# A change to a kernel

A Trainium2 kernel in raw Bass. Each change is traced through the code before it is run; then its result is given, and at the end why.

## The kernel

This version passes the check below. Parts that the changes do not touch are left out, as marked.

~~~python
import concourse.bass as bass
from concourse import mybir
from contextlib import ExitStack
def macaron_block_kernel(nc, x, ln_gamma, ln_beta, w_qkv, w_out, b_out, w_gate, w_up, w_down, out):
    fp32, fp32r, bf16, i32 = mybir.dt.float32, mybir.dt.float32r, mybir.dt.bfloat16, mybir.dt.int32
    ALU, ACT, AX = mybir.AluOpType, mybir.ActivationFunctionType, mybir.AxisListType
    P = 128
    BATCH, SEQ, D = x.shape
    assert D == P
    QT = SEQ // P
    INNER = w_out.shape[1]
    DH = 64
    HEADS = INNER // DH
    PAIRS = HEADS // 2
    HID = w_gate.shape[0]
    HJ = HID // P
    assert HJ == 3
    SCALE_INT8 = 1.0 / 127.0
    SM_SCALE = DH ** -0.5
    EPS = 1e-5
    MASKED = -3.0e38
    WJ = 3 * HJ
    NPREP = 13
    POFF = [0, P, 3 * P, 6 * P]
    PCOLS = 10 * P
    TOFF = [P, 5 * P, 8 * P, 10 * P]
    TCOLS = 11 * P
    TGROUPS = [(P, [(0, q) for q in range(4)]),
# ... lines 29 to 33 left out
    with ctx:
        def sb(name, shape, dt=fp32):
            return ctx.enter_context(nc.sbuf_tensor(name, shape, dt))
        def sem(name):
            return ctx.enter_context(nc.semaphore(name))
# ... lines 39 to 42 left out
        minus_half = sb("minus_half", [P, QT])
        gamma = sb("gamma", [P, 1])
        beta = sb("beta", [P, 1])
        bout = sb("bout", [P, 1])
# ... lines 47 to 58 left out
        xa_hi = sb("xa_hi", [P, BATCH * SEQ], fp32r)
        xa_lo = sb("xa_lo", [P, BATCH * SEQ], fp32r)
        KINDS = ("ffn", "attn")
        VAR_EPS = {"ffn": (1.0, EPS), "attn": (1.0 + EPS, EPS * EPS)}
# ... lines 63 to 68 left out
        xn = {k: sb(f"xn_{k}", [P, QT, D]) for k in KINDS}
        xT_hi = sb("xT_hi", [P, SEQ], fp32r)
# ... lines 71 to 73 left out
        h_hi = sb("h_hi", [P, HJ, SEQ], fp32r)
        h_lo = sb("h_lo", [P, HJ, SEQ], fp32r)
        yT = sb("yT", [P, SEQ])
        xa_f = sb("xa_f", [P, SEQ])
        m_st = sb("m_st", [P, 2, 2 * P], fp32r)
        xv = sb("xv", [P, 2, SEQ], fp32r)
        xq = [xT_hi, xT_lo]
# ... lines 81 to 90 left out
        pt_hi = [sb(f"pt_hi{h}", [P, TCOLS], fp32r) for h in range(2)]
        pt_lo = [sb(f"pt_lo{h}", [P, TCOLS], fp32r) for h in range(2)]
        bank = [ctx.enter_context(nc.psum_tensor(f"bank{i}", [P, SEQ], fp32)) for i in range(8)]
        b_xT, b_g, b_u, b_d, b_back, b_xa = bank[0], bank[1:3], bank[3:5], bank[5], bank[6], bank[7]
        b_s01, b_s2, b_s3 = bank[0], bank[1], bank[2]
        b_t = [bank[3], bank[4]]
        b_x = [bank[5], bank[6]]
        b_y = bank[7]
        SBANK = {3: (b_s3, lambda h: 0), 2: (b_s2, lambda h: 0), 1: (b_s01, lambda h: 2 * P), 0: (b_s01, lambda h: h * P)}
        S_ORDER = [(0, 3), (0, 2), (0, 0), (1, 3), (1, 2), (1, 1)]
        E_ORDER = [(0, 3), (0, 2), (0, 1), (0, 0), (1, 0), (1, 3), (1, 2), (1, 1)]
        NS, NE = len(S_ORDER), len(E_ORDER)
        def s_count(n, h, q):
            return NS * n + S_ORDER.index((0, 0) if (h, q) in ((0, 1), (1, 0)) else (h, q)) + 1
        def e_count(n, h, q):
            return NE * n + E_ORDER.index((h, q)) + 1
        s_ld_ffn, s_ld_x0, s_ld_x = sem("ld_ffn"), sem("ld_x0"), sem("ld_x")
        s_ld_attn, s_ld_vec = sem("ld_attn"), sem("ld_vectors")
        s_ident, s_mask, s_zero = sem("ident_ready"), sem("mask_ready"), sem("zeros_ready")
        s_wf = sem("ffn_w_scaled")
        s_pp, s_ph, s_pl = sem("prep_product"), sem("prep_hi"), sem("prep_lo")
# ... lines 112 to 115 left out
        s_xn = {k: sem(f"normed_{k}") for k in KINDS}
        s_nmr = {k: sem(f"minus_mean_rstd_{k}") for k in KINDS}
        s_xT, s_xh, s_xl = sem("xT_psum"), sem("xT_hi"), sem("xT_lo")
        s_gate, s_up, s_silu, s_h = sem("gate"), sem("up"), sem("silu"), sem("h")
        s_hh, s_hl, s_hl1 = sem("h_hi"), sem("h_lo_0_2"), sem("h_lo_1")
        s_dn, s_yT = sem("down"), sem("ffn_yT")
        s_bk, s_x1 = sem("ffn_back"), sem("ffn_added")
        s_xaT, s_xaf, s_xah, s_xal = sem("xa_psum"), sem("xa_f"), sem("xa_hi"), sem("xa_lo")
# ... lines 124 to 126 left out
        s_T, s_phi, s_plo, s_pv = sem("probsT"), sem("pt_hi"), sem("pt_lo"), sem("pv")
        s_y, s_yb, s_fin = sem("attn_yT"), sem("attn_back"), sem("attn_added")
# ... lines 129 to 134 left out
        def seq_slice(t, b):
            return t[:, bass.ds(b * SEQ, SEQ)]
        def tiles(b):
            return xres[:, bass.ds(b * QT, QT), :]
        def attention_loop(eng, pair):
            pair(0, 0, 0, tail=False)
            with eng.Fori(0, BATCH - 1) as b:
                with eng.Fori(0, PAIRS // 2 - 1) as j:
                    pair(1, b, b * PAIRS + 2 * j + 1)
                    pair(0, b, b * PAIRS + 2 * j + 2)
                pair(1, b, b * PAIRS + (PAIRS - 1))
                pair(0, b + 1, b * PAIRS + PAIRS, done=b)
            with eng.Fori(0, PAIRS // 2 - 1) as j:
                pair(1, BATCH - 1, 2 * j + (1 + (BATCH - 1) * PAIRS))
                pair(0, BATCH - 1, 2 * j + (2 + (BATCH - 1) * PAIRS))
            pair(1, BATCH - 1, BATCH * PAIRS - 1, nxt=False)
        def ffn_phase(step, eng, m0, tail_steps):
            attn = tail_steps is not None
            last = BATCH - 1
            step(0, m0, prev=False, prev2=False, attn=attn)
            if attn:
# ... lines 156 to 160 left out
            step(last, m0 + last, nxt=False, nxt2=False, prev2=attn, attn=attn)
            step(last + 1, m0 + last + 1, cur=False, nxt=False, nxt2=False, prev2=attn, attn=attn)
            if attn:
                tail_steps[0]()
                step(last + 2, m0 + last + 2, cur=False, nxt=False, nxt2=False, prev=False)
                tail_steps[1]()
        block = ctx.enter_context(nc.Block())
        @block.sync
        def _(sp):
            sp.dma_start(xres[:, 0:QT, :], x_v[:, 0:QT, :]).then_inc(s_ld_x0, 16)
            wi = wffn_i[:, :].rearrange("p (w d) -> p w d", d=P)
            sp.dma_start(wi[:, 0:HJ, :], w_gate.rearrange("(j p) d -> p j d", p=P)).then_inc(s_ld_ffn, 16)
            sp.dma_start(wffn_i[:, 2 * HID:3 * HID], w_down).then_inc(s_ld_ffn, 16)
            sp.dma_start(xres[:, QT:, :], x_v[:, QT:, :]).then_inc(s_ld_x, 16)
            sp.dma_start(wqkv_sb[:, :, :], w_qkv.rearrange("(r p) d -> p r d", p=P)).then_inc(s_ld_attn, 16)
            sp.dma_start(wo_sb[:, :], w_out).then_inc(s_ld_attn, 16)
            sp.wait_ge(s_pl, NPREP - 2)
            sp.wait_ge(s_xal, BATCH)
            def stage_m(j, n):
                if not isinstance(n, int):
                    sp.wait_ge(s_t, 2 * n)
                sp.dma_start(m_st[:, 0, :].bitcast(fp32), m_hi[:, bass.ds(j * 2 * P, 2 * P)].bitcast(fp32)).then_inc(s_mst, 16)
                sp.dma_start(m_st[:, 1, :].bitcast(fp32), m_lo[:, bass.ds(j * 2 * P, 2 * P)].bitcast(fp32)).then_inc(s_mst, 16)
            def stage_x(b):
                if not isinstance(b, int):
                    sp.wait_ge(s_u, 2 * PAIRS * b)
                sp.dma_start(xv[:, 0, :].bitcast(fp32), seq_slice(xa_hi, b).bitcast(fp32)).then_inc(s_xv, 16)
                sp.dma_start(xv[:, 1, :].bitcast(fp32), seq_slice(xa_lo, b).bitcast(fp32)).then_inc(s_xv, 16)
                if not isinstance(b, int):
                    sp.wait_ge(s_s, NS * PAIRS * b)
                sp.dma_start(xq[0][:, :].bitcast(fp32), seq_slice(xa_hi, b).bitcast(fp32)).then_inc(s_xq, 16)
                sp.dma_start(xq[1][:, :].bitcast(fp32), seq_slice(xa_lo, b).bitcast(fp32)).then_inc(s_xq, 16)
            stage_m(0, 0)
            stage_x(0)
            with sp.Fori(1, PAIRS) as j:
                stage_m(j, j)
            with sp.Fori(1, BATCH) as b:
                stage_m(0, b * PAIRS)
                stage_x(b)
                with sp.Fori(1, PAIRS) as j:
# ... lines 201 to 206 left out
        def _(pool):
# ... lines 208 to 224 left out
            def factors(k, i):
                pool.wait_ge(s_ve[k], i + 1)
                pool.tensor_tensor(rstd[k][:, :], vareps[k][:, :], minus_half[:, :], ALU.pow).then_inc(s_rs[k], 1)
                pool.wait_ge(s_rs[k], i + 1)
                pool.tensor_tensor(nmr[k][:, :], negmean[k][:, :], rstd[k][:, :], ALU.mult).then_inc(s_nmr[k], 1)
            def ffn_step(c, m, cur=True, nxt=True, nxt2=True, prev=True, prev2=True, attn=True):
                if nxt2:
                    pool.wait_ge(s_xn["ffn"], m + 2)
                    factors("ffn", m + 2)
                if cur:
                    pool.wait_ge(s_hh, HJ * m + 2)
                    pool.tensor_tensor(h_lo[:, 1, :], h_f[:, 1, :], h_hi[:, 1, :].bitcast(fp32),
                                       ALU.subtract).then_inc(s_hl1, 1)
                if prev and attn:
                    if prev2:
                        pool.wait_ge(s_xn["attn"], c - 1)
                    factors("attn", c - 1)
                if prev2:
                    pool.wait_ge(s_xah, c - 1)
                    pool.tensor_tensor(seq_slice(xa_lo, c - 2), xa_f[:, :], seq_slice(xa_hi, c - 2).bitcast(fp32),
                                       ALU.subtract).then_inc(s_xal, 1)
            def nothing():
                pass
            factors("ffn", 0)
            pool.wait_ge(s_xn["ffn"], 1)
            factors("ffn", 1)
            ffn_phase(ffn_step, pool, 0, (nothing, nothing))
            def normalise(n, h, q):
                cols = prob[h][:, POFF[q]:POFF[q] + P * (q + 1)]
                pool.wait_ge(s_rc, e_count(n, h, q))
                pool.sem_inc(s_held, 1)
                pool.tensor_scalar(cols, cols, rrec[:, h, q:q + 1], 1.0, ALU.mult, ALU.mult).then_inc(s_nrm, 1)
            with pool.Fori(0, BATCH * PAIRS) as n:
                for h, q in E_ORDER:
                    normalise(n, h, q)
            factors("ffn", BATCH)
            pool.wait_ge(s_xn["ffn"], BATCH + 1)
            factors("ffn", BATCH + 1)
            ffn_phase(ffn_step, pool, BATCH, None)
        @block.scalar
        def _(act):
# ... lines 266 to 274 left out
            def tile_of(chunk):
                return lambda t: xres[:, bass.ds(chunk * QT + t, 1), :].rearrange("p a d -> p (a d)")
            def norm(k, i, src):
                act.wait_ge(s_nmr[k], i + 1)
                for t in range(QT):
                    last = act.activation(xn[k][:, t, :], src(t), ACT.Identity, bias=nmr[k][:, t:t + 1],
                                          scale=rstd[k][:, t:t + 1])
                last.then_inc(s_xn[k], 1)
            def ffn_step(c, m, cur=True, nxt=True, nxt2=True, prev=True, prev2=True, attn=True):
                def hidden(j):
                    act.wait_ge(s_gate, HJ * m + (j + 1))
                    act.activation(silu_g[:, j % 2, :], b_g[j % 2][:, :], ACT.Silu).then_inc(s_silu, 1)
                def hidden_hi(j):
                    act.wait_ge(s_h, HJ * m + (j + 1))
                    act.activation(h_hi[:, j, :], h_f[:, j % 2, :], ACT.Copy).then_inc(s_hh, 1)
                if cur:
                    hidden(0)
                if prev:
                    act.wait_ge(s_dn, m)
                    act.activation(yT[:, :], b_d[:, :], ACT.Copy).then_inc(s_yT, 1)
                if cur:
                    hidden_hi(0)
                    hidden(1)
                if prev2:
                    if not isinstance(c, int) or c > 2:
                        act.wait_ge(s_xaT, c - 2)
                    norm("attn", c - 2, tile_of(c - 2))
                if cur:
                    hidden_hi(1)
                    hidden(2)
                if nxt:
                    act.wait_ge(s_xT, m + 2)
                    act.activation(xT_hi[:, :], b_xT[:, :], ACT.Copy).then_inc(s_xh, 1)
                if cur:
                    hidden_hi(2)
                if nxt2:
                    norm("ffn", m + 2, tile_of(c + 2))
                if prev2:
                    act.wait_ge(s_xaf, c - 1)
                    act.activation(seq_slice(xa_hi, c - 2), xa_f[:, :], ACT.Copy).then_inc(s_xah, 1)
            def prepare_m_wo():
                for i in range(4):
                    act.wait_ge(s_pp, i + 4)
                    act.activation(four_heads(m_hi, i), four(bank[i + 3]), ACT.Copy, scale=SM_SCALE).then_inc(s_ph, 1)
                for i in range(2):
                    act.wait_ge(s_pp, i + 8)
                    act.activation(woT[:, i * SEQ:(i + 1) * SEQ], bank[i][:, :], ACT.Copy).then_inc(s_ph, 1)
            def prepare_n():
                for i in range(4):
                    act.wait_ge(s_pp, i + 10)
                    act.activation(four_heads(n_hi, i), four(bank[i + 3]), ACT.Copy).then_inc(s_ph, 1)
            def first_input(m):
                norm("ffn", m, tile_of(0))
                act.wait_ge(s_xT, m + 1)
                act.activation(xT_hi[:, :], b_xT[:, :], ACT.Copy).then_inc(s_xh, 1)
                norm("ffn", m + 1, tile_of(1))
            first_input(0)
            ffn_phase(ffn_step, act, 0, (prepare_m_wo, prepare_n))
            def pt_split(h, k, groups):
                if groups[0] == 0 and (not isinstance(k, int) or k > 1):
                    act.wait_ge(s_pv, k - 1)
                for g in groups:
                    off, w = TGROUPS[g][0], P * len(TGROUPS[g][1])
                    act.wait_ge(s_T, 3 * k + (g + 1))
                    act.activation(pt_hi[h][:, off:off + w], b_t[g % 2][:, 0:w], ACT.Copy).then_inc(s_phi, 1)
            def softmax(h, n):
                for eh, q in (E_ORDER[0:5] if h == 0 else E_ORDER[5:8]):
                    if not isinstance(n, int) or n > 0:
                        if q == 3:
                            act.wait_ge(s_T, 6 * n - 3 + 3 * h)
                        if (eh, q) == (1, 0):
                            act.wait_ge(s_T, 6 * n - 2)
                    sbank, off = SBANK[q]
                    act.wait_ge(s_max, s_count(n, eh, q))
                    act.activation(prob[eh][:, POFF[q]:POFF[q] + P * (q + 1)],
                                   sbank[:, off(eh):off(eh) + P * (q + 1)],
                                   ACT.Exp, bias=negm[:, eh, q:q + 1], scale=1.0,
                                   accum_out=rsum[:, eh, q:q + 1]).then_inc(s_exp, 1)
            def attn_y(b):
                act.wait_ge(s_pv, HEADS * (b + 1))
                act.activation(yT[:, :], b_y[:, :], ACT.Identity, bias=bout[:, :], scale=1.0).then_inc(s_y, 1)
            def scores_side(m):
                for h in range(2):
                    act.wait_ge(s_t, 2 * m + (h + 1))
                    if not isinstance(m, int) or m > 0:
                        act.wait_ge(s_s, NS * m - (3 if h == 0 else 0))
                    act.activation(t_hi[:, :, h, :], four(b_x[h]), ACT.Copy).then_inc(s_xhi, 1)
            def values_hi(buf, n, i):
# ... lines 363 to 365 left out
            def pair(i, b, n, tail=True, done=None, nxt=True):
                if tail:
                    pt_split(1, 2 * n - 1, (2,))
                softmax(0, n)
                values_hi(i, n, 0)
                values_hi(i, n, 1)
                if done is not None:
                    attn_y(done)
                pt_split(0, 2 * n, (0, 1, 2))
                softmax(1, n)
                if nxt:
                    scores_side(n + 1)
                pt_split(1, 2 * n + 1, (0, 1))
            scores_side(0)
            attention_loop(act, pair)
            pt_split(1, BATCH * HEADS - 1, (2,))
            attn_y(BATCH - 1)
            first_input(BATCH)
            ffn_phase(ffn_step, act, BATCH, None)
        @block.vector
        def _(dve):
            def stats(k, i, src):
                dve.sem_inc(s_held, 1)
                for t in range(QT):
                    last = dve.bn_stats(bnst[k][:, t, :], src(t))
                last.then_inc(s_st[k], 1)
                dve.wait_ge(s_st[k], i + 1)
                dve.sem_inc(s_held, 1)
                for t in range(QT):
                    last = dve.bn_aggr(bnmv[k][:, t, :], bnst[k][:, t, :])
                last.then_inc(s_mv[k], 1)
                dve.wait_ge(s_mv[k], i + 1)
                dve.tensor_scalar(negmean[k][:, :], bnmv[k][:, :, 0], -1.0, None, ALU.mult)
                dve.tensor_scalar(vareps[k][:, :], bnmv[k][:, :, 1], *VAR_EPS[k], ALU.mult, ALU.add).then_inc(s_ve[k], 1)
            def tile_of(chunk):
                return lambda t: xres[:, bass.ds(chunk * QT + t, 1), :].rearrange("p a d -> p (a d)")
            def flat(chunk):
                return tiles(chunk).rearrange("p t d -> p (t d)")
            def input_lo(m):
                dve.wait_ge(s_xh, m + 1)
                dve.tensor_tensor(xT_lo[:, :], b_xT[:, :], xT_hi[:, :].bitcast(fp32), ALU.subtract).then_inc(s_xl, 1)
            def hidden(m, j):
                dve.wait_ge(s_silu, HJ * m + (j + 1))
                dve.wait_ge(s_up, HJ * m + (j + 1))
                if j == 0 and (not isinstance(m, int) or m > 0):
                    dve.wait_ge(s_hl, 2 * m)
                if j == 2:
                    dve.wait_ge(s_hl, 2 * m + 1)
                dve.tensor_tensor(h_f[:, j % 2, :], silu_g[:, j % 2, :], b_u[j % 2][:, :], ALU.mult).then_inc(s_h, 1)
            def hidden_lo(m, j):
                dve.wait_ge(s_hh, HJ * m + (j + 1))
                dve.tensor_tensor(h_lo[:, j, :], h_f[:, j % 2, :], h_hi[:, j, :].bitcast(fp32),
                                  ALU.subtract).then_inc(s_hl, 1)
            def ffn_step(c, m, cur=True, nxt=True, nxt2=True, prev=True, prev2=True, attn=True):
                if cur:
                    hidden(m, 0)
                if nxt2:
                    stats("ffn", m + 2, tile_of(c + 2))
                if cur:
                    hidden_lo(m, 0)
                    hidden(m, 1)
                if prev:
                    dve.wait_ge(s_bk, m)
                    dve.scalar_tensor_tensor(flat(c - 1), b_back[:, :], 0.5, flat(c - 1),
                                             ALU.mult, ALU.add).then_inc(s_x1, 1)
                if cur:
                    hidden(m, 2)
                if nxt:
                    input_lo(m + 1)
                if cur:
                    hidden_lo(m, 2)
                if prev2:
                    if not isinstance(c, int) or c > 2:
                        dve.wait_ge(s_xal, c - 2)
                    dve.wait_ge(s_xaT, c - 1)
                    dve.tensor_scalar(xa_f[:, :], b_xa[:, :], gamma[:, :], beta[:, :],
                                      ALU.mult, ALU.add).then_inc(s_xaf, 1)
                if prev and attn:
                    dve.wait_ge(s_x1, c)
                    stats("attn", c - 1, tile_of(c - 1))
            def prepare_m():
                for i in range(4):
                    dve.wait_ge(s_ph, i + 4)
                    dve.scalar_tensor_tensor(four_heads(m_lo, i), four(bank[i + 3]), SM_SCALE,
                                             four_heads(m_hi, i).bitcast(fp32), ALU.mult, ALU.subtract).then_inc(s_pl, 1)
            def prepare_n():
                for i in range(4):
                    dve.wait_ge(s_ph, i + 10)
                    dve.tensor_tensor(four_heads(n_lo, i), four(bank[i + 3]), four_heads(n_hi, i).bitcast(fp32),
                                      ALU.subtract).then_inc(s_pl, 1)
            dve.wait_ge(s_ld_x0, 16)
            stats("ffn", 0, tile_of(0))
            dve.wait_ge(s_ld_ffn, 48)
            dve.tensor_scalar(wffn_f[:, :], wffn_i[:, :], SCALE_INT8, None, ALU.mult).then_inc(s_wf, 1)
            for i in range(3):
                cols = slice(i * SEQ, min((i + 1) * SEQ, WJ * P))
                dve.wait_ge(s_ph, i + 1)
                dve.tensor_tensor(wffn_lo[:, cols], bank[i + 5][:, 0:cols.stop - cols.start],
                                  wffn_hi[:, cols].bitcast(fp32), ALU.subtract).then_inc(s_pl, 1)
            input_lo(0)
            dve.wait_ge(s_ld_x, 16)
            dve.wait_ge(s_ld_vec, 48)
            stats("ffn", 1, tile_of(1))
            ffn_phase(ffn_step, dve, 0, (prepare_m, prepare_n))
            def pt_split(h, k, groups):
                for g in groups:
                    off, w = TGROUPS[g][0], P * len(TGROUPS[g][1])
                    dve.wait_ge(s_phi, 3 * k + (g + 1))
                    dve.tensor_tensor(pt_lo[h][:, off:off + w], b_t[g % 2][:, 0:w],
                                      pt_hi[h][:, off:off + w].bitcast(fp32), ALU.subtract).then_inc(s_plo, 1)
# ... lines 476 to 483 left out
            def recip(n, h, q):
                dve.wait_ge(s_exp, e_count(n, h, q))
                dve.reciprocal(rrec[:, h, q:q + 1], rsum[:, h, q:q + 1]).then_inc(s_rc, 1)
            def values_lo(buf, n, i):
                rows = slice(2 * i, 2 * i + 2)
                dve.wait_ge(s_xhi, 4 * n + (i + 3))
                dve.tensor_tensor(u_lo[buf][:, rows, :, :].rearrange("p k h d -> p (k h d)"), b_x[i][:, :],
                                  u_hi[buf][:, rows, :, :].rearrange("p k h d -> p (k h d)").bitcast(fp32),
                                  ALU.subtract).then_inc(s_xlo, 1)
# ... lines 493 to 503 left out
                if h == 0:
                    recip(n, 0, 0)
                    recip(n, 1, 0)
            def attn_add(b):
                dve.wait_ge(s_yb, b + 1)
                dve.tensor_tensor(tiles(b).rearrange("p t d -> p (t d)"), b_t[1][:, :],
                                  tiles(b).rearrange("p t d -> p (t d)"), ALU.add).then_inc(s_fin, 1)
            def scores_side(m):
                for h in range(2):
                    dve.wait_ge(s_xhi, 4 * m + (h + 1))
                    dve.tensor_tensor(t_lo[:, :, h, :], four(b_x[h]), t_hi[:, :, h, :].bitcast(fp32),
                                      ALU.subtract).then_inc(s_xlo, 1)
            def pair(i, b, n, tail=True, done=None, nxt=True):
                softmax(0, n, tail)
                values_lo(i, n, 0)
                values_lo(i, n, 1)
                pt_split(0, 2 * n, (0, 1))
                softmax(1, n, True)
                if done is not None:
                    attn_add(done)
                if nxt:
                    scores_side(n + 1)
                pt_split(1, 2 * n + 1, (0, 1))
            scores_side(0)
            attention_loop(dve, pair)
            pt_split(1, BATCH * HEADS - 1, (2,))
            dve.wait_ge(s_fin, BATCH - 1)
            stats("ffn", BATCH, tile_of(0))
            attn_add(BATCH - 1)
            dve.wait_ge(s_fin, BATCH)
            input_lo(BATCH)
            stats("ffn", BATCH + 1, tile_of(1))
            ffn_phase(ffn_step, dve, BATCH, None)
        @block.tensor
        def _(pe):
# ... lines 539 to 549 left out
            def transpose4(dst, src):
                for t in range(QT):
                    last = pe.transpose(dst[:, t * P:(t + 1) * P], src(t), ident[:, :])
                return last
            def ffn_input(m):
                pe.wait_ge(s_xn["ffn"], m + 1)
                transpose4(b_xT, lambda t: xn["ffn"][:, t, :]).then_inc(s_xT, 1)
            def ffn_w(part, j):
                cols = slice((part * HJ + j) * P, (part * HJ + j + 1) * P)
                return wffn_hi[:, cols], wffn_lo[:, cols]
            def gate_up(m, j):
                if j == 0 and (not isinstance(m, int) or m > 0):
                    pe.wait_ge(s_h, HJ * m)
                if j == 2:
                    pe.wait_ge(s_h, HJ * m + 1)
                split_product(b_g[j % 2][:, :], ffn_w(0, j), (xT_hi[:, :], xT_lo[:, :])).then_inc(s_gate, 1)
                split_product(b_u[j % 2][:, :], ffn_w(1, j), (xT_hi[:, :], xT_lo[:, :])).then_inc(s_up, 1)
            def down(m, j):
                if j == 1:
                    pe.wait_ge(s_hl1, m + 1)
                else:
                    pe.wait_ge(s_hl, 2 * m + (1 if j == 0 else 2))
                last = split_product(b_d[:, :], ffn_w(2, j), (h_hi[:, j, :], h_lo[:, j, :]),
                                     start=j == 0, stop=j == HJ - 1)
                if j == HJ - 1:
                    last.then_inc(s_dn, 1)
            def ffn_step(c, m, cur=True, nxt=True, nxt2=True, prev=True, prev2=True, attn=True):
                if cur:
                    pe.wait_ge(s_xl, m + 1)
                    gate_up(m, 0)
                if prev:
                    down(m - 1, 2)
                if cur:
                    gate_up(m, 1)
                if prev:
                    pe.wait_ge(s_yT, m)
                    transpose4(b_back, lambda t: yT[:, t * P:(t + 1) * P]).then_inc(s_bk, 1)
                if cur:
                    gate_up(m, 2)
                if nxt:
                    ffn_input(m + 1)
                if cur:
                    down(m, 0)
                if prev2:
                    pe.wait_ge(s_xn["attn"], c - 1)
                    if not isinstance(c, int) or c > 2:
                        pe.wait_ge(s_xaf, c - 2)
                    transpose4(b_xa, lambda t: xn["attn"][:, t, :]).then_inc(s_xaT, 1)
                if cur:
                    down(m, 1)
            def head_rows(part, head):
# ... lines 601 to 603 left out
            def prepare_m_wo():
                pe.wait_ge(s_x1, BATCH)
                pe.wait_ge(s_ld_attn, 32)
                for i in range(4):
                    for k, head in enumerate(heads_of(i)):
                        last = pe.matmul(bank[i + 3][:, k * P:(k + 1) * P], head_rows(1, head), head_rows(0, head),
                                         start=True, stop=True)
                    last.then_inc(s_pp, 1)
                for i in range(2):
                    for k in range(4):
                        last = pe.transpose(bank[i][:, k * P:(k + 1) * P],
                                            wo_sb[:, (4 * i + k) * P:(4 * i + k + 1) * P], ident[:, :])
                    last.then_inc(s_pp, 1)
            def prepare_n():
                pe.wait_ge(s_ph, 9)
                for i in range(4):
                    pe.wait_ge(s_pl, i + 4)
                    for k, head in enumerate(heads_of(i)):
                        half = slice(DH * (head % 2), DH * (head % 2) + DH)
                        last = pe.matmul(bank[i + 3][:, k * P:(k + 1) * P], head_rows(2, head),
                                         woT[half, (head // 2) * P:(head // 2 + 1) * P], start=True, stop=True)
                    last.then_inc(s_pp, 1)
            ffn_input(0)
            pe.wait_ge(s_pl, 3)
            ffn_phase(ffn_step, pe, 0, (prepare_m_wo, prepare_n))
            pe.wait_ge(s_xal, BATCH)
            pe.wait_ge(s_pl, NPREP - 2)
            pe.wait_ge(s_mask, 3)
            pe.wait_ge(s_zero, 6)
            def transpose_probs(h, k, groups, done=None):
                for g in groups:
                    if g == 0:
# ... lines 636 to 696 left out
                        last = split_product(b_x[i][:, (kt % 2) * 2 * P:(kt % 2 + 1) * 2 * P],
                                             (xv[:, 0, rows], xv[:, 1, rows]), (n_hi[:, cols], n_lo[:, cols]))
                    last.then_inc(s_u, 1)
            def attn_back():
                transpose4(b_t[1], lambda t: yT[:, t * P:(t + 1) * P]).then_inc(s_yb, 1)
            def scores_side(b, m):
                pe.wait_ge(s_mst, 32 * (m + 1))
                for h in range(2):
                    if not isinstance(m, int) or m > 0:
                        pe.wait_ge(s_xlo, 4 * m - 1 + h)
                    cols = slice(h * P, (h + 1) * P)
                    split_product(b_x[h][:, :], (m_st[:, 0, cols], m_st[:, 1, cols]),
                                  (seq_slice(xa_hi, b), seq_slice(xa_lo, b))).then_inc(s_t, 1)
            def pair(i, b, n, tail=True, done=None, nxt=True):
# ... lines 711 to 720 left out
                scores(1, b, n, (1,))
                if done is not None:
                    pe.wait_ge(s_plo, 6 * n + 2)
                    pe.wait_ge(s_y, done + 1)
                    attn_back()
                if nxt:
                    scores_side((n + 1) // PAIRS, n + 1)
                probs_values(0, 2 * n, i, n, first=done is not None or not tail, done=done)
                transpose_probs(1, 2 * n + 1, (0, 1), done)
            scores_side(0, 0)
            attention_loop(pe, pair)
            k = BATCH * HEADS - 1
            transpose_probs(1, k, (2,))
            probs_values(1, k, 1, BATCH * PAIRS - 1, last_of_seq=True)
            ffn_input(BATCH)
            pe.wait_ge(s_y, BATCH)
            attn_back()
            ffn_phase(ffn_step, pe, BATCH, None)
_INS = ['L0_attn_x', 'L0_attn_ln_gamma', 'L0_attn_ln_beta', 'L0_attn_w_qkv', 'L0_attn_w_out', 'L0_attn_b_out',
        'L0_ffn_w_gate', 'L0_ffn_w_up', 'L0_ffn_w_down']
def kernel(**inputs):
# ... lines 742 to 747 left out
    for name in _INS:
        a = _np.ascontiguousarray(inputs[name])
        arrays[f"in_{name}_dram"] = a
        args.append(nc.dram_tensor(f"in_{name}_dram", a.shape, _mybir.dt.from_np(a.dtype), kind="ExternalInput").ap())
    shape = arrays["in_L0_attn_x_dram"].shape
    args.append(nc.dram_tensor("out_0_dram", shape, _mybir.dt.float32, kind="ExternalOutput").ap())
# ... lines 754 to 757 left out
~~~

## The check

Each version is built for the chip and then run in the instruction-level simulator with its race detector on. The run must end, and the outputs must be finite and agree with the reference within bounds. A version can fail by a data race, a semaphore race, a deadlock, NaN or inf, wrong values, a read of memory that it has not written, or a refusal by the build. The simulator fills memory that was never written with NaN and refuses most reads of bytes that still belong to an earlier tile. The race detector takes semaphore waits and drains, with what follows from them, as order. Queue order serves between TensorE's matmuls and transposes, except in the row-tile case below; on another engine it does not order a compute instruction's write after an earlier compute instruction's read, whatever the distance. It also counts as data races, when nothing orders them, two engines on one PSUM bank and 32-partition quadrant, reads included; two matmuls from different row tiles of one tiling mode into one bank and quadrant; and two Pool instructions in which different Q7 cores both read or both write the same 16 partitions, the cores being counted from each operand's start partition. A wait on an engine's compute instruction covers its earlier compute instructions. Most reads of SBUF or PSUM bytes last written under another tensor's name are refused, padding included.

## Change 1, to the kernel above

~~~diff
--- before.py
+++ after.py
@@ -74,6 +74,7 @@
         h_hi = sb("h_hi", [P, HJ, SEQ], fp32r)
         h_lo = sb("h_lo", [P, HJ, SEQ], fp32r)
         yT = sb("yT", [P, SEQ])
+        table = sb("table", [P, 1])
         xa_f = sb("xa_f", [P, SEQ])
         m_st = sb("m_st", [P, 2, 2 * P], fp32r)
         xv = sb("xv", [P, 2, SEQ], fp32r)
@@ -91,7 +92,7 @@
         pt_hi = [sb(f"pt_hi{h}", [P, TCOLS], fp32r) for h in range(2)]
         pt_lo = [sb(f"pt_lo{h}", [P, TCOLS], fp32r) for h in range(2)]
         bank = [ctx.enter_context(nc.psum_tensor(f"bank{i}", [P, SEQ], fp32)) for i in range(8)]
-        b_xT, b_g, b_u, b_d, b_back, b_xa = bank[0], bank[1:3], bank[3:5], bank[5], bank[6], bank[7]
+        b_xT, b_g, b_d, b_back, b_u, b_xa = bank[0], bank[1:3], bank[3], bank[4], bank[5:7], bank[7]
         b_s01, b_s2, b_s3 = bank[0], bank[1], bank[2]
         b_t = [bank[3], bank[4]]
         b_x = [bank[5], bank[6]]
@@ -148,8 +149,8 @@
                 pair(1, BATCH - 1, 2 * j + (1 + (BATCH - 1) * PAIRS))
                 pair(0, BATCH - 1, 2 * j + (2 + (BATCH - 1) * PAIRS))
             pair(1, BATCH - 1, BATCH * PAIRS - 1, nxt=False)
-        def ffn_phase(step, eng, m0, tail_steps):
-            attn = tail_steps is not None
+        def ffn_phase(step, eng, m0, prepare):
+            attn = prepare is not None
             last = BATCH - 1
             step(0, m0, prev=False, prev2=False, attn=attn)
             if attn:
@@ -161,9 +162,7 @@
             step(last, m0 + last, nxt=False, nxt2=False, prev2=attn, attn=attn)
             step(last + 1, m0 + last + 1, cur=False, nxt=False, nxt2=False, prev2=attn, attn=attn)
             if attn:
-                tail_steps[0]()
-                step(last + 2, m0 + last + 2, cur=False, nxt=False, nxt2=False, prev=False)
-                tail_steps[1]()
+                prepare()
         block = ctx.enter_context(nc.Block())
         @block.sync
         def _(sp):
@@ -174,20 +173,23 @@
             sp.dma_start(xres[:, QT:, :], x_v[:, QT:, :]).then_inc(s_ld_x, 16)
             sp.dma_start(wqkv_sb[:, :, :], w_qkv.rearrange("(r p) d -> p r d", p=P)).then_inc(s_ld_attn, 16)
             sp.dma_start(wo_sb[:, :], w_out).then_inc(s_ld_attn, 16)
-            sp.wait_ge(s_pl, NPREP - 2)
-            sp.wait_ge(s_xal, BATCH)
             def stage_m(j, n):
                 if not isinstance(n, int):
                     sp.wait_ge(s_t, 2 * n)
+                else:
+                    sp.wait_ge(s_pl, 7)
                 sp.dma_start(m_st[:, 0, :].bitcast(fp32), m_hi[:, bass.ds(j * 2 * P, 2 * P)].bitcast(fp32)).then_inc(s_mst, 16)
                 sp.dma_start(m_st[:, 1, :].bitcast(fp32), m_lo[:, bass.ds(j * 2 * P, 2 * P)].bitcast(fp32)).then_inc(s_mst, 16)
             def stage_x(b):
                 if not isinstance(b, int):
                     sp.wait_ge(s_u, 2 * PAIRS * b)
+                sp.wait_ge(s_xal, b + 1)
                 sp.dma_start(xv[:, 0, :].bitcast(fp32), seq_slice(xa_hi, b).bitcast(fp32)).then_inc(s_xv, 16)
                 sp.dma_start(xv[:, 1, :].bitcast(fp32), seq_slice(xa_lo, b).bitcast(fp32)).then_inc(s_xv, 16)
                 if not isinstance(b, int):
                     sp.wait_ge(s_s, NS * PAIRS * b)
+                else:
+                    sp.wait_ge(s_up, HJ * BATCH)
                 sp.dma_start(xq[0][:, :].bitcast(fp32), seq_slice(xa_hi, b).bitcast(fp32)).then_inc(s_xq, 16)
                 sp.dma_start(xq[1][:, :].bitcast(fp32), seq_slice(xa_lo, b).bitcast(fp32)).then_inc(s_xq, 16)
             stage_m(0, 0)
@@ -227,11 +229,15 @@
                 pool.tensor_tensor(rstd[k][:, :], vareps[k][:, :], minus_half[:, :], ALU.pow).then_inc(s_rs[k], 1)
                 pool.wait_ge(s_rs[k], i + 1)
                 pool.tensor_tensor(nmr[k][:, :], negmean[k][:, :], rstd[k][:, :], ALU.mult).then_inc(s_nmr[k], 1)
+            def attn_lo(i):
+                pool.wait_ge(s_xah, i + 1)
+                pool.tensor_tensor(seq_slice(xa_lo, i), xa_f[:, :], seq_slice(xa_hi, i).bitcast(fp32),
+                                   ALU.subtract).then_inc(s_xal, 1)
             def ffn_step(c, m, cur=True, nxt=True, nxt2=True, prev=True, prev2=True, attn=True):
                 if nxt2:
                     pool.wait_ge(s_xn["ffn"], m + 2)
                     factors("ffn", m + 2)
-                if cur:
+                if cur and attn:
                     pool.wait_ge(s_hh, HJ * m + 2)
                     pool.tensor_tensor(h_lo[:, 1, :], h_f[:, 1, :], h_hi[:, 1, :].bitcast(fp32),
                                        ALU.subtract).then_inc(s_hl1, 1)
@@ -240,24 +246,24 @@
                         pool.wait_ge(s_xn["attn"], c - 1)
                     factors("attn", c - 1)
                 if prev2:
-                    pool.wait_ge(s_xah, c - 1)
-                    pool.tensor_tensor(seq_slice(xa_lo, c - 2), xa_f[:, :], seq_slice(xa_hi, c - 2).bitcast(fp32),
-                                       ALU.subtract).then_inc(s_xal, 1)
-            def nothing():
-                pass
+                    attn_lo(c - 2)
             factors("ffn", 0)
             pool.wait_ge(s_xn["ffn"], 1)
             factors("ffn", 1)
-            ffn_phase(ffn_step, pool, 0, (nothing, nothing))
+            ffn_phase(ffn_step, pool, 0, lambda: attn_lo(BATCH - 1))
             def normalise(n, h, q):
                 cols = prob[h][:, POFF[q]:POFF[q] + P * (q + 1)]
                 pool.wait_ge(s_rc, e_count(n, h, q))
                 pool.sem_inc(s_held, 1)
                 pool.tensor_scalar(cols, cols, rrec[:, h, q:q + 1], 1.0, ALU.mult, ALU.mult).then_inc(s_nrm, 1)
-            with pool.Fori(0, BATCH * PAIRS) as n:
+            with pool.Fori(0, BATCH * PAIRS - 1) as n:
                 for h, q in E_ORDER:
                     normalise(n, h, q)
+            for h, q in E_ORDER[0:5]:
+                normalise(BATCH * PAIRS - 1, h, q)
             factors("ffn", BATCH)
+            for h, q in E_ORDER[5:]:
+                normalise(BATCH * PAIRS - 1, h, q)
             pool.wait_ge(s_xn["ffn"], BATCH + 1)
             factors("ffn", BATCH + 1)
             ffn_phase(ffn_step, pool, BATCH, None)
@@ -280,7 +286,23 @@
                     last = act.activation(xn[k][:, t, :], src(t), ACT.Identity, bias=nmr[k][:, t:t + 1],
                                           scale=rstd[k][:, t:t + 1])
                 last.then_inc(s_xn[k], 1)
+            def input_hi(m):
+                act.wait_ge(s_xT, m + 1)
+                act.activation(xT_hi[:, :], b_xT[:, :], ACT.Copy).then_inc(s_xh, 1)
+            def attn_norm(i):
+                if not isinstance(i, int) or i > 0:
+                    act.wait_ge(s_xaT, i)
+                norm("attn", i, tile_of(i))
+            def attn_hi(i):
+                act.wait_ge(s_xaf, i + 1)
+                act.activation(seq_slice(xa_hi, i), xa_f[:, :], ACT.Copy).then_inc(s_xah, 1)
+            def attn_y(b):
+                act.wait_ge(s_pv, HEADS * (b + 1))
+                act.activation(yT[:, :], b_y[:, :], ACT.Identity, bias=bout[:, :], scale=1.0).then_inc(s_y, 1)
+            def load_table(func):
+                act.activation(table[:, :], minus_half[:, 0:1], func)
             def ffn_step(c, m, cur=True, nxt=True, nxt2=True, prev=True, prev2=True, attn=True):
+                last_phase_begins = isinstance(m, int) and m == BATCH and not attn
                 def hidden(j):
                     act.wait_ge(s_gate, HJ * m + (j + 1))
                     act.activation(silu_g[:, j % 2, :], b_g[j % 2][:, :], ACT.Silu).then_inc(s_silu, 1)
@@ -289,29 +311,29 @@
                     act.activation(h_hi[:, j, :], h_f[:, j % 2, :], ACT.Copy).then_inc(s_hh, 1)
                 if cur:
                     hidden(0)
+                if last_phase_begins:
+                    attn_y(BATCH - 1)
                 if prev:
                     act.wait_ge(s_dn, m)
                     act.activation(yT[:, :], b_d[:, :], ACT.Copy).then_inc(s_yT, 1)
                 if cur:
                     hidden_hi(0)
                     hidden(1)
+                if last_phase_begins:
+                    norm("ffn", BATCH + 1, tile_of(1))
                 if prev2:
-                    if not isinstance(c, int) or c > 2:
-                        act.wait_ge(s_xaT, c - 2)
-                    norm("attn", c - 2, tile_of(c - 2))
+                    attn_norm(c - 2)
                 if cur:
                     hidden_hi(1)
                     hidden(2)
                 if nxt:
-                    act.wait_ge(s_xT, m + 2)
-                    act.activation(xT_hi[:, :], b_xT[:, :], ACT.Copy).then_inc(s_xh, 1)
+                    input_hi(m + 1)
                 if cur:
                     hidden_hi(2)
                 if nxt2:
                     norm("ffn", m + 2, tile_of(c + 2))
                 if prev2:
-                    act.wait_ge(s_xaf, c - 1)
-                    act.activation(seq_slice(xa_hi, c - 2), xa_f[:, :], ACT.Copy).then_inc(s_xah, 1)
+                    attn_hi(c - 2)
             def prepare_m_wo():
                 for i in range(4):
                     act.wait_ge(s_pp, i + 4)
@@ -323,13 +345,18 @@
                 for i in range(4):
                     act.wait_ge(s_pp, i + 10)
                     act.activation(four_heads(n_hi, i), four(bank[i + 3]), ACT.Copy).then_inc(s_ph, 1)
-            def first_input(m):
-                norm("ffn", m, tile_of(0))
-                act.wait_ge(s_xT, m + 1)
-                act.activation(xT_hi[:, :], b_xT[:, :], ACT.Copy).then_inc(s_xh, 1)
-                norm("ffn", m + 1, tile_of(1))
-            first_input(0)
-            ffn_phase(ffn_step, act, 0, (prepare_m_wo, prepare_n))
+            def prepare():
+                prepare_m_wo()
+                attn_norm(BATCH - 1)
+                load_table(ACT.Exp)
+                prepare_n()
+                attn_hi(BATCH - 1)
+            norm("ffn", 0, tile_of(0))
+            act.wait_ge(s_zero, 6)
+            load_table(ACT.Silu)
+            input_hi(0)
+            norm("ffn", 1, tile_of(1))
+            ffn_phase(ffn_step, act, 0, prepare)
             def pt_split(h, k, groups):
                 if groups[0] == 0 and (not isinstance(k, int) or k > 1):
                     act.wait_ge(s_pv, k - 1)
@@ -350,9 +377,6 @@
                                    sbank[:, off(eh):off(eh) + P * (q + 1)],
                                    ACT.Exp, bias=negm[:, eh, q:q + 1], scale=1.0,
                                    accum_out=rsum[:, eh, q:q + 1]).then_inc(s_exp, 1)
-            def attn_y(b):
-                act.wait_ge(s_pv, HEADS * (b + 1))
-                act.activation(yT[:, :], b_y[:, :], ACT.Identity, bias=bout[:, :], scale=1.0).then_inc(s_y, 1)
             def scores_side(m):
                 for h in range(2):
                     act.wait_ge(s_t, 2 * m + (h + 1))
@@ -375,28 +399,36 @@
                 softmax(1, n)
                 if nxt:
                     scores_side(n + 1)
+                else:
+                    norm("ffn", BATCH, tile_of(0))
+                    load_table(ACT.Silu)
                 pt_split(1, 2 * n + 1, (0, 1))
             scores_side(0)
             attention_loop(act, pair)
+            input_hi(BATCH)
             pt_split(1, BATCH * HEADS - 1, (2,))
-            attn_y(BATCH - 1)
-            first_input(BATCH)
             ffn_phase(ffn_step, act, BATCH, None)
         @block.vector
         def _(dve):
-            def stats(k, i, src):
+            def stats_tiles(k, src):
                 dve.sem_inc(s_held, 1)
                 for t in range(QT):
                     last = dve.bn_stats(bnst[k][:, t, :], src(t))
                 last.then_inc(s_st[k], 1)
+            def stats_merge(k, i):
                 dve.wait_ge(s_st[k], i + 1)
                 dve.sem_inc(s_held, 1)
                 for t in range(QT):
                     last = dve.bn_aggr(bnmv[k][:, t, :], bnst[k][:, t, :])
                 last.then_inc(s_mv[k], 1)
+            def stats_end(k, i):
                 dve.wait_ge(s_mv[k], i + 1)
                 dve.tensor_scalar(negmean[k][:, :], bnmv[k][:, :, 0], -1.0, None, ALU.mult)
                 dve.tensor_scalar(vareps[k][:, :], bnmv[k][:, :, 1], *VAR_EPS[k], ALU.mult, ALU.add).then_inc(s_ve[k], 1)
+            def stats(k, i, src):
+                stats_tiles(k, src)
+                stats_merge(k, i)
+                stats_end(k, i)
             def tile_of(chunk):
                 return lambda t: xres[:, bass.ds(chunk * QT + t, 1), :].rearrange("p a d -> p (a d)")
             def flat(chunk):
@@ -415,34 +447,53 @@
             def hidden_lo(m, j):
                 dve.wait_ge(s_hh, HJ * m + (j + 1))
                 dve.tensor_tensor(h_lo[:, j, :], h_f[:, j % 2, :], h_hi[:, j, :].bitcast(fp32),
-                                  ALU.subtract).then_inc(s_hl, 1)
+                                  ALU.subtract).then_inc(s_hl1 if j == 1 else s_hl, 1)
+            def attn_add(b):
+                dve.wait_ge(s_yb, b + 1)
+                dve.tensor_tensor(flat(b), b_t[1][:, :], flat(b), ALU.add).then_inc(s_fin, 1)
+            def attn_input(i):
+                if not isinstance(i, int) or i > 0:
+                    dve.wait_ge(s_xal, i)
+                dve.wait_ge(s_xaT, i + 1)
+                dve.tensor_scalar(xa_f[:, :], b_xa[:, :], gamma[:, :], beta[:, :],
+                                  ALU.mult, ALU.add).then_inc(s_xaf, 1)
             def ffn_step(c, m, cur=True, nxt=True, nxt2=True, prev=True, prev2=True, attn=True):
+                last_phase_begins = isinstance(m, int) and m == BATCH and not attn
                 if cur:
                     hidden(m, 0)
                 if nxt2:
-                    stats("ffn", m + 2, tile_of(c + 2))
+                    stats_tiles("ffn", tile_of(c + 2))
                 if cur:
                     hidden_lo(m, 0)
+                if nxt2:
+                    stats_merge("ffn", m + 2)
+                if cur:
                     hidden(m, 1)
+                if nxt2:
+                    stats_end("ffn", m + 2)
+                if last_phase_begins:
+                    attn_add(BATCH - 1)
                 if prev:
                     dve.wait_ge(s_bk, m)
                     dve.scalar_tensor_tensor(flat(c - 1), b_back[:, :], 0.5, flat(c - 1),
                                              ALU.mult, ALU.add).then_inc(s_x1, 1)
+                if prev and attn:
+                    dve.wait_ge(s_x1, c)
+                    stats_tiles("attn", tile_of(c - 1))
+                if cur and not attn:
+                    hidden_lo(m, 1)
                 if cur:
                     hidden(m, 2)
                 if nxt:
                     input_lo(m + 1)
+                if prev and attn:
+                    stats_merge("attn", c - 1)
                 if cur:
                     hidden_lo(m, 2)
+                if prev and attn:
+                    stats_end("attn", c - 1)
                 if prev2:
-                    if not isinstance(c, int) or c > 2:
-                        dve.wait_ge(s_xal, c - 2)
-                    dve.wait_ge(s_xaT, c - 1)
-                    dve.tensor_scalar(xa_f[:, :], b_xa[:, :], gamma[:, :], beta[:, :],
-                                      ALU.mult, ALU.add).then_inc(s_xaf, 1)
-                if prev and attn:
-                    dve.wait_ge(s_x1, c)
-                    stats("attn", c - 1, tile_of(c - 1))
+                    attn_input(c - 2)
             def prepare_m():
                 for i in range(4):
                     dve.wait_ge(s_ph, i + 4)
@@ -466,7 +517,11 @@
             dve.wait_ge(s_ld_x, 16)
             dve.wait_ge(s_ld_vec, 48)
             stats("ffn", 1, tile_of(1))
-            ffn_phase(ffn_step, dve, 0, (prepare_m, prepare_n))
+            def prepare():
+                prepare_m()
+                prepare_n()
+                attn_input(BATCH - 1)
+            ffn_phase(ffn_step, dve, 0, prepare)
             def pt_split(h, k, groups):
                 for g in groups:
                     off, w = TGROUPS[g][0], P * len(TGROUPS[g][1])
@@ -504,10 +559,6 @@
                 if h == 0:
                     recip(n, 0, 0)
                     recip(n, 1, 0)
-            def attn_add(b):
-                dve.wait_ge(s_yb, b + 1)
-                dve.tensor_tensor(tiles(b).rearrange("p t d -> p (t d)"), b_t[1][:, :],
-                                  tiles(b).rearrange("p t d -> p (t d)"), ALU.add).then_inc(s_fin, 1)
             def scores_side(m):
                 for h in range(2):
                     dve.wait_ge(s_xhi, 4 * m + (h + 1))
@@ -515,6 +566,9 @@
                                       ALU.subtract).then_inc(s_xlo, 1)
             def pair(i, b, n, tail=True, done=None, nxt=True):
                 softmax(0, n, tail)
+                if not nxt:
+                    dve.wait_ge(s_fin, BATCH - 1)
+                    stats("ffn", BATCH, tile_of(0))
                 values_lo(i, n, 0)
                 values_lo(i, n, 1)
                 pt_split(0, 2 * n, (0, 1))
@@ -526,12 +580,8 @@
                 pt_split(1, 2 * n + 1, (0, 1))
             scores_side(0)
             attention_loop(dve, pair)
+            input_lo(BATCH)
             pt_split(1, BATCH * HEADS - 1, (2,))
-            dve.wait_ge(s_fin, BATCH - 1)
-            stats("ffn", BATCH, tile_of(0))
-            attn_add(BATCH - 1)
-            dve.wait_ge(s_fin, BATCH)
-            input_lo(BATCH)
             stats("ffn", BATCH + 1, tile_of(1))
             ffn_phase(ffn_step, dve, BATCH, None)
         @block.tensor
@@ -558,6 +608,8 @@
                 cols = slice((part * HJ + j) * P, (part * HJ + j + 1) * P)
                 return wffn_hi[:, cols], wffn_lo[:, cols]
             def gate_up(m, j):
+                if j == 0:
+                    pe.wait_ge(s_xl, m + 1)
                 if j == 0 and (not isinstance(m, int) or m > 0):
                     pe.wait_ge(s_h, HJ * m)
                 if j == 2:
@@ -573,16 +625,28 @@
                                      start=j == 0, stop=j == HJ - 1)
                 if j == HJ - 1:
                     last.then_inc(s_dn, 1)
+            def attn_back(b):
+                pe.wait_ge(s_y, b + 1)
+                transpose4(b_t[1], lambda t: yT[:, t * P:(t + 1) * P]).then_inc(s_yb, 1)
+            def attn_input(i):
+                pe.wait_ge(s_xn["attn"], i + 1)
+                if not isinstance(i, int) or i > 0:
+                    pe.wait_ge(s_xaf, i)
+                transpose4(b_xa, lambda t: xn["attn"][:, t, :]).then_inc(s_xaT, 1)
             def ffn_step(c, m, cur=True, nxt=True, nxt2=True, prev=True, prev2=True, attn=True):
-                if cur:
-                    pe.wait_ge(s_xl, m + 1)
+                last_phase_begins = isinstance(m, int) and m == BATCH and not attn
+                if cur and not last_phase_begins:
                     gate_up(m, 0)
                 if prev:
                     down(m - 1, 2)
                 if cur:
                     gate_up(m, 1)
+                if last_phase_begins:
+                    attn_back(BATCH - 1)
                 if prev:
                     pe.wait_ge(s_yT, m)
+                    if isinstance(m, int) and m == BATCH + 1:
+                        pe.wait_ge(s_fin, BATCH)
                     transpose4(b_back, lambda t: yT[:, t * P:(t + 1) * P]).then_inc(s_bk, 1)
                 if cur:
                     gate_up(m, 2)
@@ -591,10 +655,7 @@
                 if cur:
                     down(m, 0)
                 if prev2:
-                    pe.wait_ge(s_xn["attn"], c - 1)
-                    if not isinstance(c, int) or c > 2:
-                        pe.wait_ge(s_xaf, c - 2)
-                    transpose4(b_xa, lambda t: xn["attn"][:, t, :]).then_inc(s_xaT, 1)
+                    attn_input(c - 2)
                 if cur:
                     down(m, 1)
             def head_rows(part, head):
@@ -625,8 +686,11 @@
                     last.then_inc(s_pp, 1)
             ffn_input(0)
             pe.wait_ge(s_pl, 3)
-            ffn_phase(ffn_step, pe, 0, (prepare_m_wo, prepare_n))
-            pe.wait_ge(s_xal, BATCH)
+            def prepare():
+                prepare_m_wo()
+                prepare_n()
+                attn_input(BATCH - 1)
+            ffn_phase(ffn_step, pe, 0, prepare)
             pe.wait_ge(s_pl, NPREP - 2)
             pe.wait_ge(s_mask, 3)
             pe.wait_ge(s_zero, 6)
@@ -697,9 +761,8 @@
                         last = split_product(b_x[i][:, (kt % 2) * 2 * P:(kt % 2 + 1) * 2 * P],
                                              (xv[:, 0, rows], xv[:, 1, rows]), (n_hi[:, cols], n_lo[:, cols]))
                     last.then_inc(s_u, 1)
-            def attn_back():
-                transpose4(b_t[1], lambda t: yT[:, t * P:(t + 1) * P]).then_inc(s_yb, 1)
             def scores_side(b, m):
+                pe.wait_ge(s_xal, b + 1)
                 pe.wait_ge(s_mst, 32 * (m + 1))
                 for h in range(2):
                     if not isinstance(m, int) or m > 0:
@@ -721,20 +784,18 @@
                 scores(1, b, n, (1,))
                 if done is not None:
                     pe.wait_ge(s_plo, 6 * n + 2)
-                    pe.wait_ge(s_y, done + 1)
-                    attn_back()
+                    attn_back(done)
                 if nxt:
                     scores_side((n + 1) // PAIRS, n + 1)
                 probs_values(0, 2 * n, i, n, first=done is not None or not tail, done=done)
                 transpose_probs(1, 2 * n + 1, (0, 1), done)
             scores_side(0, 0)
             attention_loop(pe, pair)
+            ffn_input(BATCH)
             k = BATCH * HEADS - 1
             transpose_probs(1, k, (2,))
+            gate_up(BATCH, 0)
             probs_values(1, k, 1, BATCH * PAIRS - 1, last_of_seq=True)
-            ffn_input(BATCH)
-            pe.wait_ge(s_y, BATCH)
-            attn_back()
             ffn_phase(ffn_step, pe, BATCH, None)
 _INS = ['L0_attn_x', 'L0_attn_ln_gamma', 'L0_attn_ln_beta', 'L0_attn_w_qkv', 'L0_attn_w_out', 'L0_attn_b_out',
         'L0_ffn_w_gate', 'L0_ffn_w_up', 'L0_ffn_w_down']
~~~

### Trace

1. The hunks, in order.
 - `table` [P,1] is added.
 - FFN banks move: `b_d` to bank 3, `b_back` to bank 4, `b_u` to banks 5 and 6.
 - `ffn_phase` takes one `prepare()` and drops step last+2.
 - SP: the waits on `s_pl` and `s_xal` move into `stage_m` and `stage_x`, and an `s_up` wait is added.
 - Pool: `attn_lo` is split out, `h_lo[1]` is done only in phase 1, and `factors("ffn", BATCH)` falls inside the last pair.
 - ACT: `input_hi`, `attn_norm`, `attn_hi` and `load_table` are added. `attn_y(BATCH-1)` and `norm("ffn", BATCH+1)` move into the first step of phase 2. `norm("ffn", BATCH)` moves into the last pair.
 - DVE: `stats` is cut into tiles, merge and end, which are spread through the step. `attn_input` moves behind the attn statistics. `attn_add(BATCH-1)` moves into the step.
 - PE: `gate_up(BATCH,0)` goes before the last `probs_values`, `ffn_input(BATCH)` goes earlier, and `attn_back` goes into the step.

2. `table`: does `load_table` read written bytes? It reads `minus_half[:, 0:1]` after `act.wait_ge(s_zero, 6)`. The memsets are left out; that wait is the printed guard. The growth is 4 bytes per partition, so no space question arises.

3. Last pair and banks: does `ffn_input(BATCH)` overwrite scores in bank 0 that are still being read? It waits `s_xn["ffn"]` >= BATCH+1, and that norm stands behind `softmax(1,n)` on ACT. All exps are therefore done, and each exp waited on `s_max`. Bank 0 is free. `gate_up(BATCH,0)` writes banks 1 and 5 after `s_xl` >= BATCH+1. DVE's `input_lo(BATCH)` stands behind `values_lo` and behind the groups (0,1) of the last pt_split, so bank 5 has been read, and bank 4 too before `attn_back`.

4. Deadlock in the last pair? ACT's `norm("ffn", BATCH)` needs Pool's `factors("ffn", BATCH)`. Pool reaches it after five normalises, whose recips include `recip(n,0,0)` and `recip(n,1,0)` at the end of DVE's `softmax(0)`. DVE's stats follow directly and wait `s_fin` >= BATCH-1, met by the adds with done = 0..BATCH-2. No cycle shows there.

5. The DVE-internal buffers of the split statistics: `stats_merge` waits on `s_st`, whose bn_stats stand after the previous `stats_end`, so the reads of `bnmv` are covered. `stats_tiles` overwrites `bnst` after the previous `stats_end` waited on `s_mv`. Both close.

6. `negmean` and `vareps` are single per kind. `stats_end` on DVE writes them; Pool's `factors` reads them with `pow` and `mult`. What orders Pool's read of item i-1 before DVE's write of item i?
 For "ffn" at a middle step, m = 3: `stats_end` writes item 5 and Pool must have finished item 4. ACT's `norm("ffn", 4)` sits at the end of step 2, after `s_nmr` >= 5, and `hidden(0)` of step 3 follows it. DVE's `hidden(3,0)` waits `s_silu` >= 10. That is ordered.
 In phase 1, step 0, `norm("ffn", 1)` stands before `ffn_phase` and the same wait covers it.

7. The same question for phase 2, step 0 (m = BATCH, c = 0, `nxt2` true). DVE runs `stats("ffn", BATCH+1)`, then `hidden(m,0)`, tiles, `hidden_lo(m,0)`, merge, `hidden(m,1)`, then `stats_end("ffn", BATCH+2)`.
 The Pool reads to be covered are `factors("ffn", BATCH+1)`, whose mult increments `s_nmr` to BATCH+2. The only printed waiter on that value is ACT's `norm("ffn", BATCH+1, tile_of(1))`, now placed after `hidden_hi(0); hidden(1)`.
 DVE's waits up to `stats_end` are `s_silu` 3·BATCH+1 and +2, `s_up` 3·BATCH+1 and +2, `s_hl` 2·BATCH, `s_hh` 3·BATCH+1 and, on DVE's own increment, `s_st` BATCH+3. On ACT all the producers stand before that norm.
 Does PE supply the order? Its waits reach Pool through the normalised probabilities, and those normalises precede `factors("ffn", BATCH+1)` in Pool's program. The PE wait lines for them are left out, but Pool's increments after that `factors` begin in step 0, with another `factors` behind `s_xn` >= BATCH+2. Nothing DVE has waited on follows the mult. `stats_end`'s own `s_mv` wait is DVE's own increment.
 DVE's writes of `negmean["ffn"]` and `vareps["ffn"]` are thus unordered against Pool's reads. Before the change `first_input` ran that norm ahead of `hidden(0)`, so `s_silu` carried the order.

8. The "attn" kind at a middle step, c = 3: `stats_end("attn", 2)` needs Pool done with item 1. `attn_norm(1)` on ACT stands before `hidden(2)`, and DVE's `hidden(m,2)` waits `s_silu` >= 3m+3. Covered.
 Now step last+1: c = BATCH, `cur=False`, `prev2` true. There is no `hidden`. DVE waits `s_bk` >= BATCH, `s_x1` >= BATCH, `s_st` and `s_mv`, then writes `negmean["attn"]` for item BATCH-1. Only afterwards does `attn_input(BATCH-2)` wait `s_xal` >= BATCH-2.
 Pool's read is `factors("attn", BATCH-2)` in its step c = BATCH-1, followed there by `attn_lo(BATCH-3)`, which raises `s_xal` to BATCH-2. In the old order that `s_xal` wait came before `stats("attn", c-1)`.
 Does `s_bk` cover it? The transposes wait `s_yT` >= BATCH, and ACT's yT copy stands before `attn_norm(BATCH-2)` in that step. PE's `down(BATCH-1,1)` waits `s_hl1` >= BATCH, but Pool's `h_lo[1]` stands before `factors("attn", BATCH-2)` in that step. The last `s_xal` wait DVE made was for BATCH-3, from Pool's step BATCH-2. So this pair is open too.

9. Does the engine model excuse either one? The Trainium skill's architecture page says engines run their own instruction streams and synchronise only through semaphores. A long gap in time between DVE and Pool is therefore no order. `s_held` has only printed increments; no wait on it is visible.

10. Remaining places, briefly. `stage_x(0)` overwrites xT_hi and xT_lo after `s_up` >= 3·BATCH, that is after the last gate and up products of phase 1, so it closes. `attn_add(BATCH-1)` reads bank 4 as `b_t[1]`; PE's `s_h` >= 3·(BATCH+1) wait in `gate_up`, met by DVE's `hidden(BATCH,2)` behind that add, holds back the next `b_back` transposes, so it closes. `stats("ffn", BATCH+1)` reads chunk 1, complete when BATCH is at least 3; the shape is not printed.

11. Weighing. Two write-after-read pairs lost their carrier. The earlier is `stats_end("attn", BATCH-1)` against `factors("attn", BATCH-2)` at the tail of phase 1. The later is `stats_end("ffn", BATCH+2)` against `factors("ffn", BATCH+1)` at the start of phase 2. Values would probably still be right in timing, since Pool normally finishes long before, but a detector that takes only waits as order should report the first. No deadlock or refusal was found on printed lines. The forecast is a data race between DVE and Pool on `negmean`/`vareps`.

Verdict before the run: it fails with a data race (chance of passing: 10 in 100).

### Result

The version failed with a data race.

~~~text
RaceCondition: Single-core race (core 0)
WRITE(negmean_attn) without proper synchronization with prior op READ(negmean_attn) which is Pool instruction #59, but this WRITE is only synchronized with Pool instructions through #57.
Prior Instruction I-288 :  PL TensorTensor wait:S[rstd_attn]>=7 out=[dt.float32@nmr_attn_set:[[4, 128], [1, 4]]] in=[dt.float32@negmean_attn_set:[[4, 128], [1, 4]], dt.float32@rstd_attn_set:[[4, 128], [1, 4]]] op=AluOpType.mult  update:S[minus_mean_rstd_attn]++1
Current Instruction I-1932 : DVE TensorScalarPtr wait:S[meanvar_attn]>=8 out=[dt.float32@negmean_attn_set:[[4, 128], [1, 4]]] in=[dt.float32@bnmv_attn_set:[[8, 128], [2, 4]], -1] op0=AluOpType.mult reverse0=False op1=AluOpType.bypass reverse1=False apply_transpose=False is_tensor_scalar_addr=False is_scalar_tensor_tensor=False is_tensor_tensor_scan=False negate_second_output=False 
~~~

## Trying a fix

Step 8 found this fault. With BATCH = 8, `s_mv` >= 8 belongs to DVE's `stats_end("attn", 7)`; `rstd_attn` >= 7 belongs to Pool's #59, the `mult` of `factors("attn", 6)`. DVE's order reaches only #57. Step 7 names the FFN twin; `s_nmr[k]` >= i in `stats_end` serves both.

~~~diff
--- before.py
+++ after.py
@@ -423,4 +423,6 @@
                 last.then_inc(s_mv[k], 1)
             def stats_end(k, i):
+                if not isinstance(i, int) or i > 0:
+                    dve.wait_ge(s_nmr[k], i)
                 dve.wait_ge(s_mv[k], i + 1)
                 dve.tensor_scalar(negmean[k][:, :], bnmv[k][:, :, 0], -1.0, None, ALU.mult)
~~~

Item i-1's `mult` raises `s_nmr[k]` to i, and it follows the `pow` that reads `vareps`, so both reads are covered for both kinds. Pool reaches those factors without needing DVE's current `stats_end`, and item i's increment must follow `s_ve`, so no deadlock or semaphore race shows. The risk left is another fault in the bank moves or the reordered tail, which the first report hid, perhaps resting on left-out waits. Chance of passing: 85 in 100.

The patched version passed the check.

The run confirms that `s_nmr[k]` >= i closes the reported race and that the check finds no further fault or deadlock in the patched version; the patched version was not run on a chip. The patch cures the fault. The one helper serves both kinds, so step 7's pair is mended too, though not tested alone. By the printed lines the wait is new order only at those two places, where DVE gives up overlapping its write with Pool's factors. All parts of the change stay.

## Why change 1 failed

The deciding rule is the check's: only waits and drains, with what follows from them, put a write after another engine's read. Before the change two waits in the step led back to that `mult`: `s_xal` >= 6, and `s_xaT` >= 7 through PE's transposes and ACT's `norm`. The Trainium skill's architecture page calls unsynced access a real hazard. A chip has no order here either; whether Pool's reads would ever come that late there was not run.

The trace in hindsight. Step 8 decided it: the step c = BATCH, the two items and the lost `s_xal` wait all hold. With BATCH = 8 its numbers recount as items 6 and 7, `s_xal` 6 needed and 5 last waited.

The result settles that the attn pair is met first, as step 11 ranked it, and that BATCH exceeds the 3 left open in step 10. The second pair, in step 7, was not reached. By the printed lines it is open in the failing version (not run alone); in the patched version `stats_end` waits `s_nmr["ffn"]` >= BATCH + 2, which closes it. Steps 3 and 4 rested partly on left-out lines; the passing run met no fault there.

To carry over. When a change moves a wait or splits a block into pieces spread through a pipelined step, check for every single-buffered tile which wait or drain now carries the other engine's last read to the next write, above all in the tail steps where the usual carrier, here `hidden`, does not run, and where the instruction that waited for the read has moved behind the carrier's producer, as in step 7.
